# A change to a kernel

A Trainium2 kernel in Tile for eight cores. Each change is traced through the code before it is run; then its result is given, and at the end why.

## The inputs

From the reference program:

~~~python
kernel_name = 'mk_adj_resnorm_d2_adj_256_fabafa'
def setup_float32(seed: int = 0):
    np.random.seed(seed)
    _w = jnp.asarray
    def _rec_inputs():
        import jax
        import jax.numpy as jnp
        _gk = jax.random.key(0)
        x = -0.0002928 + 1 * jax.random.normal(jax.random.fold_in(_gk, 1), (16, 1024, 256), jnp.float32)
        _a = jax.random.bernoulli(jax.random.fold_in(_gk, 2), 0.03125, (1024, 1024))
        _a = jnp.logical_or(_a, jnp.swapaxes(_a, -1, -2))
        _a = jnp.logical_or(_a, jnp.eye(1024, dtype=bool))
        _af = _a.astype(jnp.float32)
        _af = _af * jax.random.uniform(jax.random.fold_in(_gk, 3), (1024, 1024), jnp.float32, 0.05, 5.06092)
        adj = _af
        return x, adj
    x, adj = _rec_inputs()
    def _L0_gnn_setup():
        import jax, jax.numpy as jnp
        import numpy as np
        HEADS = 4
        key = jax.random.key(0)
        k1, k2, k3 = jax.random.split(key, 3)
        B, N, C = (16, 1024, 256)
        x = jax.random.normal(k1, (B, N, C), dtype=jnp.float32)
        para = jnp.ones((1, C, 32, 32), dtype=jnp.float32)
        adj = jax.random.normal(k2, (N, N), dtype=jnp.float32)
        kv_w = jax.random.normal(k3, (C, 2 * C), dtype=jnp.float32) * 0.02
        return {'x': x, 'para': para, 'adj': adj, 'kv_w': kv_w}
    _L0_gnn_all = _L0_gnn_setup()
    _L0_gnn_in = {k: v for k, v in _L0_gnn_all.items() if k in ('para', 'kv_w', )}
    del _L0_gnn_all
    def _L1_gnn_setup():
        import jax, jax.numpy as jnp
        import numpy as np
        EPS = 1e-05
        def _batchnorm(x, gamma, beta):
            mu = jnp.mean(x, axis=0)
            var = jnp.var(x, axis=0)
            return (x - mu) * jax.lax.rsqrt(var + EPS) * gamma + beta
        key = jax.random.key(0)
        ks = jax.random.split(key, 4)
        b, n, d, h, o = (32, 2048, 256, 512, 256)
        features = jax.random.normal(ks[0], (b, n, d), dtype=jnp.float32)
        A = jax.random.uniform(ks[1], (n, n), dtype=jnp.float32)
        lim1 = float(np.sqrt(6.0 / (d + h)))
        W1 = jax.random.uniform(ks[2], (h, d), minval=-lim1, maxval=lim1, dtype=jnp.float32)
        b1 = jnp.zeros((h,), jnp.float32)
        lim2 = float(np.sqrt(6.0 / (h + o)))
        W2 = jax.random.uniform(ks[3], (o, h), minval=-lim2, maxval=lim2, dtype=jnp.float32)
        b2 = jnp.zeros((o,), jnp.float32)
        g1 = jnp.ones((h,), jnp.float32)
        be1 = jnp.zeros((h,), jnp.float32)
        g2 = jnp.ones((o,), jnp.float32)
        be2 = jnp.zeros((o,), jnp.float32)
        return {'features': features, 'A': A, 'W1': W1, 'b1': b1, 'g1': g1, 'be1': be1, 'W2': W2, 'b2': b2, 'g2': g2, 'be2': be2}
    _L1_gnn_all = _L1_gnn_setup()
    _L1_gnn_in = {k: v for k, v in _L1_gnn_all.items() if k in ('W1', 'b1', 'g1', 'be1', 'W2', 'b2', 'g2', 'be2', )}
    del _L1_gnn_all
    return {
        "x": x,
        "adj": adj,
        "L0_gnn_para": _L0_gnn_in["para"],
        "L0_gnn_kv_w": _L0_gnn_in["kv_w"],
        "L1_gnn_W1": _L1_gnn_in["W1"],
        "L1_gnn_b1": _L1_gnn_in["b1"],
        "L1_gnn_g1": _L1_gnn_in["g1"],
        "L1_gnn_be1": _L1_gnn_in["be1"],
        "L1_gnn_W2": _L1_gnn_in["W2"],
        "L1_gnn_b2": _L1_gnn_in["b2"],
        "L1_gnn_g2": _L1_gnn_in["g2"],
        "L1_gnn_be2": _L1_gnn_in["be2"],
    }
def setup_inputs():
    return {k: jnp.asarray(v).astype(jnp.bfloat16) for k, v in setup_float32(0).items()}
~~~

## The kernel

This version passes the check below. Parts that the changes do not touch are left out, as marked.

~~~python
from contextlib import ExitStack
import numpy as np
from concourse import bass, dve_ops, mybir
from concourse.kernels.custom_comms.operand import DstId, remote_transfer
from concourse.libnrt import (
    TRN2_NUM_CORES_PER_NODE,
    PhysicalAddress,
    get_dma_mask_from_physical,
    logical_to_physical_core_id,
)
from concourse.masks import make_identity
NODE = TRN2_NUM_CORES_PER_NODE
BF = mybir.dt.bfloat16
F32 = mybir.dt.float32
ACT = mybir.ActivationFunctionType
ALU = mybir.AluOpType
AX = mybir.AxisListType
B = 2
N = 1024
C = 256
T = 8
H = 4
HD = 64
HID = 512
EPS = 1e-5
FMAX = 3.4028234e38
DEN_LO, DEN_HI = 1e-20, 1e30
SM_SCALE = 1.0 * (1.0 + 1e-6) / (np.sqrt(HD) + 1e-6)
PIECES = (2, 2, 4, 4, 4)
WARM1 = 18
BUDGET, BUDGET1 = 520, 640
FILL = 700
def input_shard_spec():
    return {"x": (("core_a", "core_b", "hbm"), None, None)}
def kernel(tc, ins, outs):
# ... lines 36 to 38 left out
    ET = mybir.EngineType
    with tc.sbuf_pool(name="keep", bufs=1) as keep, ExitStack() as pstack, ExitStack() as astack:
# ... lines 41 to 43 left out
        def misc(shape=(128, 512)):
            return psm.tile(list(shape), F32, name="misc")
        def xtile():
            return psx.tile([128, 2, 512], F32, name="X")
        def otile():
            return pso.tile([128, 2, 512], F32, name="O")
        ident = keep.tile([128, 128], BF, name="ident")
        make_identity(nc, ident[:])
        eps_t = keep.tile([128, 1], F32, name="eps_t")
        nc.vector.memset(eps_t[:], EPS)
        x1 = keep.tile([128, B, T, C], BF, name="x1")
        W1T = keep.tile([128, 2, HID], BF, name="W1T")
        W2T = keep.tile([128, 4, C], BF, name="W2T")
        g1 = keep.tile([128, 4], BF, name="g1")
        be1 = keep.tile([128, 4], BF, name="be1")
        g2 = keep.tile([128, 2], BF, name="g2")
        be2 = keep.tile([128, 2], BF, name="be2")
        hraw = keep.tile([128, 4, B, N], BF, name="hraw")
        st1 = keep.tile([128, 4, 5, 3], F32, name="st1")
        nc.gpsimd.memset(st1[:], float(N))
        with tc.sbuf_pool(name="early", bufs=1) as ep, tc.sbuf_pool(name="work", bufs=2) as wp:
            xs = ep.tile([128, B, T, C], BF, name="xs")
            xT = ep.tile([128, B, 2, N], BF, name="xT")
            adj = ep.tile([128, T, N], BF, name="adj")
            AT = ep.tile([128, T, N], BF, name="AT")
            para = ep.tile([128, 2, N], BF, name="para")
            kvw = ep.tile([128, 2, 2 * C], BF, name="kvw")
            kT = ep.tile([128, B, 2, N], BF, name="kT")
            qT = ep.tile([128, B, 2, N], BF, name="qT")
            va = ep.tile([128, B, T, H, HD + 1], BF, name="va")
            att = ep.tile([128, B, T, C], BF, name="att")
            fs = ep.tile([128, B, T, C], BF, name="fs")
            aggT = ep.tile([128, B, 2, N], BF, name="aggT")
            drow = ep.tile([128, N], F32, name="drow")
            rec = ep.tile([128, B, 4, 2, 2, 2], F32, name="rec")
            nrec = B * 4 * 2 * 2 * 2
            okay = ep.tile([128, nrec], F32, name="okay")
            okn = ep.tile([128, 1], F32, name="okn")
            unsafe = ep.tile([1, 1], mybir.dt.int32, name="unsafe")
            nc.sync.dma_start_transpose(out=xT[:, 0, :, :], in_=x_d[0, :, :])
            nc.scalar.dma_start(out=kvw[:], in_=ins["L0_gnn_kv_w"].rearrange("(k p) o -> p k o", p=128))
            nc.scalar.dma_start(out=xs[:, 0, :, :], in_=x_d[0, :, :].rearrange("(t p) c -> p t c", p=128))
            av = adj_d.rearrange("(t p) m -> p t m", p=128)
            for i in range(4):
                nc.sync.dma_start(out=adj[:, 2 * i : 2 * i + 2, :], in_=av[:, 2 * i : 2 * i + 2, :])
            nc.sync.dma_start_transpose(out=xT[:, 1, :, :], in_=x_d[1, :, :])
            nc.sync.dma_start(
                out=para[:], in_=ins["L0_gnn_para"].rearrange("a (k p) h w -> p (a k) (h w)", p=128)
# ... lines 92 to 103 left out
            invc = ep.tile([128, 128], BF, name="invc")
            nc.vector.memset(invc[:], 1.0 / C)
            onec = ep.tile([128, 1], BF, name="onec")
            nc.vector.memset(onec[:], 1.0)
            warm = fs[:, 0, 0:2, :].rearrange("p t c -> p (t c)")
            nc.gpsimd.memset(warm, 0.0)
            mhalf = ep.tile([128, T], F32, name="mhalf")
            nc.vector.memset(mhalf[:], -0.5)
            ones_f = ep.tile([128, 128], F32, name="ones_f")
            nc.gpsimd.memset(ones_f[:], 1.0)
            nc.gpsimd.memset(va[:, :, :, :, HD : HD + 1], 1.0)
            cn = ep.tile([128, B, T], F32, name="cn")
            ncn = ep.tile([128, B, T], F32, name="ncn")
            nc1 = ep.tile([128, T], F32, name="nc1")
            crow, chalf, W = {}, {}, {}
            def utile(t):
                return hraw[:, t % 4, :, :].rearrange("p b n -> p (b n)").bitcast(F32)
            def mm(out_ap, lhsT, rhs, start, stop):
                nc.tensor.matmul(out_ap, lhsT=lhsT, rhs=rhs, start=start, stop=stop)
            def rowmean(ps_ap, b, hf):
                for k in range(2):
                    mm(ps_ap, invc[:], xT[:, b, k, hf * 512 : (hf + 1) * 512], k == 0, k == 1)
            def colmean(pc, b, neg):
                for t in range(T):
                    for k in range(2):
                        mm(
                            pc[:, t : t + 1], xT[:, b, k, t * 128 : (t + 1) * 128], invc[:, 0:1],
                            t == 0 and k == 0, t == T - 1 and k == 1,
                        )
                nc.vector.tensor_copy(cn[:, b, :], pc[:, 0:T])
                nc.vector.tensor_scalar(out=ncn[:, b, :], in0=pc[:, 0:T], scalar1=neg, scalar2=None, op0=ALU.mult)
            def q_evac(b, ct, n0, n1, ps_ap):
                nc.vector.custom_op(
                    dve_ops.TENSOR_MUL_SAT, out=qT[:, b, ct, n0:n1], in0=ps_ap, in1=para[:, ct, n0:n1], s0=FMAX, s1=0.0
                )
            def kT_mm(ps_ap, b, hp, n0, n1):
                for k in range(2):
                    mm(ps_ap, kvw[:, k, hp * 128 : (hp + 1) * 128], xT[:, b, k, n0:n1], k == 0, k == 1)
            def v_piece(b, t2):
                ps = misc((128, 2, C))
                for i in range(2):
                    for k in range(2):
                        mm(
                            ps[:, i, :], xT[:, b, k, (2 * t2 + i) * 128 : (2 * t2 + i + 1) * 128],
                            kvw[:, k, C : 2 * C], i == 0 and k == 0, i == 1 and k == 1,
                        )
                evac(va[:, b, 2 * t2 : 2 * t2 + 2, :, 0:HD], ps[:].rearrange("p t (h d) -> p t h d", h=H))
                yield 526
            def kT_piece(b, hp, hf):
                ps = misc()
                kT_mm(ps[:], b, hp, hf * 512, hf * 512 + 512)
                evac(kT[:, b, hp, hf * 512 : hf * 512 + 512], ps[:])
                yield 526
            def u0_abs(t):
                u = utile(t)
                nc.scalar.activation(out=u, in_=crow[0][:], func=ACT.Abs, bias=ncn[:, 0, t : t + 1])
                return u, -1.0, 0.0
            def u0_min(t):
                u = utile(t)
                nc.vector.scalar_tensor_tensor(
                    out=u, in0=crow[0][:], scalar=cn[:, 0, t : t + 1], in1=chalf[0][:], op0=ALU.min, op1=ALU.subtract
                )
                return u, 2.0, ncn[:, 0, t : t + 1]
            def w0_sig(u, sc, bias):
                sg = wp.tile([128, N], BF, name="sg", bufs=4)
                nc.scalar.activation(out=sg[:], in_=u, func=ACT.Sigmoid, scale=sc, bias=bias)
                return sg
            def w0_mult(t, sg, eng):
                W[0, t] = wp.tile([128, N], BF, name="W", bufs=9)
                eng.tensor_tensor(out=W[0, t][:], in0=sg[:], in1=adj[:, t, :], op=ALU.mult)
            U1 = {}
            def u1_tile(t, how):
                u = utile(t)
                if how == "pool":
                    nc.gpsimd.tensor_scalar(
                        out=u, in0=crow[1][:], scalar1=cn[:, 1, t : t + 1], scalar2=2.0, op0=ALU.min, op1=ALU.mult
                    )
                    nc.gpsimd.tensor_tensor(out=u, in0=u, in1=crow[1][:], op=ALU.subtract)
                    U1[t] = (u, 0.5, ncn[:, 1, t : t + 1])
                else:
                    nc.scalar.activation(out=u, in_=crow[1][:], func=ACT.Abs, bias=nc1[:, t : t + 1])
                    U1[t] = (u, -0.5, 0.0)
            deg = ep.tile([128, T], F32, name="deg")
            dinv = ep.tile([128, T], F32, name="dinv")
            nd = fs[:, 1, 0:4, :].rearrange("p t (a c) -> p (t a) c", a=2)
            ddm = aggT[:, 1, :, :].rearrange("p d n -> p (d n)").bitcast(F32).rearrange("p (t c) -> p t c", t=T)
            noti = ep.tile([128, 128], BF, name="noti")
            nc.gpsimd.tensor_scalar(out=noti[:], in0=ident[:], scalar1=-1.0, scalar2=1.0, op0=ALU.mult, op1=ALU.add)
            def diag_blocks():
                for t in range(T):
                    blk = AT[:, t, t * 128 : (t + 1) * 128]
                    nc.gpsimd.tensor_tensor(out=nd[:, t, :], in0=blk, in1=noti[:], op=ALU.mult)
                for t in range(T):
                    blk = AT[:, t, t * 128 : (t + 1) * 128]
                    nc.gpsimd.tensor_tensor(out=blk, in0=blk, in1=ident[:], op=ALU.add)
            def degrees():
                pd = misc()
                for t in range(T):
                    for k in range(T):
                        mm(pd[:, t : t + 1], adj[:, k, t * 128 : (t + 1) * 128], onec[:], t == 0 and k == 0, False)
                    for k in range(T):
                        src = nd[:, t, :] if k == t else AT[:, k, t * 128 : (t + 1) * 128]
                        mm(pd[:, t : t + 1], src, onec[:], False, t == T - 1 and k == T - 1)
                    yield 460
                nc.vector.tensor_scalar(out=deg[:], in0=pd[:, 0:T], scalar1=1.0, scalar2=None, op0=ALU.add)
                nc.gpsimd.tensor_tensor(out=dinv[:], in0=deg[:], in1=mhalf[:], op=ALU.pow)
                fill.extend([(0, None)] * 3 + [(1600, dinv_diagonals)])
            def dinv_diagonals():
                for t in range(T):
                    nc.vector.tensor_scalar(
                        out=ddm[:, t, :], in0=ident[:], scalar1=dinv[:, t : t + 1], scalar2=None, op0=ALU.mult
                    )
                dd_done.append(1)
            dd_done = []
            def drow_piece(hf):
                pr = misc()
                for i in range(4):
                    mm(pr[:, i * 128 : (i + 1) * 128], ones_f[:], ddm[:, 4 * hf + i, :], i == 0, i == 3)
                    if i % 2:
                        yield 500
                sl = slice(hf * 512, (hf + 1) * 512)
                nc.vector.tensor_copy(drow[:, sl], pr[:])
            def g1_piece(ct, hf):
                ps = misc()
                sl = slice(hf * 512, (hf + 1) * 512)
                for t in range(T):
                    mm(ps[:], xs[:, 1, t, ct * 128 : (ct + 1) * 128], W[1, t][:, sl], t == 0, t == T - 1)
                    if t % 2 == 1:
                        yield 526
                q_evac(1, ct, hf * 512, hf * 512 + 512, ps[:])
            def agg_mm(ps_ap, b, dt, nh, m0, m1):
                for mt in range(m0, m1):
                    mm(
                        ps_ap, fs[:, b, mt, dt * 128 : (dt + 1) * 128], AT[:, mt, nh * 512 : (nh + 1) * 512],
                        mt == 0, mt == T - 1,
                    )
            def agg_evac(b, dt, nh, ps_ap):
                sl = slice(nh * 512, (nh + 1) * 512)
                nc.vector.tensor_tensor(out=aggT[:, b, dt, sl], in0=ps_ap, in1=drow[:, sl], op=ALU.mult)
            def agg_piece(b, dt, nh):
                ps = misc()
                for m in range(0, T, 2):
                    agg_mm(ps[:], b, dt, nh, m, m + 2)
                    yield 526
                agg_evac(b, dt, nh, ps[:])
            def h_mm(ps_ap, b, ht, nh):
                for k in range(2):
                    mm(ps_ap, W1T[:, k, ht * 128 : (ht + 1) * 128], aggT[:, b, k, nh * 512 : (nh + 1) * 512], k == 0, k == 1)
            def h_piece(b, ht, nh):
                ps = misc()
                h_mm(ps[:], b, ht, nh)
                sl = slice(nh * 512, (nh + 1) * 512)
                evac(hraw[:, ht, b, sl], ps[:])
                yield 526
            hsum = ep.tile([128, 2, 4], F32, name="hsum")
            def h0_sums():
                for ht in range(4):
                    src = hraw[:, ht, 0, :]
                    for i, func in enumerate((ACT.Copy, ACT.Square)):
                        junk = wp.tile([128, N], BF, name="W", bufs=9)
                        nc.scalar.activation(out=junk[:], in_=src, func=func, accum_out=hsum[:, i, ht : ht + 1])
            def h0_stats():
                nc.vector.tensor_scalar(out=st1[:, :, 0, 1], in0=hsum[:, 0, :], scalar1=1.0 / N, scalar2=None, op0=ALU.mult)
                nc.vector.tensor_tensor(out=hsum[:, 0, :], in0=hsum[:, 0, :], in1=st1[:, :, 0, 1], op=ALU.mult)
                nc.vector.tensor_tensor(out=st1[:, :, 0, 2], in0=hsum[:, 1, :], in1=hsum[:, 0, :], op=ALU.subtract)
            def h1_stats(ht, nh, ps):
                nc.vector.bn_stats(st1[:, ht, 1 + 2 * nh : 3 + 2 * nh, :].rearrange("p a k -> p (a k)"), ps)
            def h_last(b, ht, nh):
                ps = bank()
                h_mm(ps[:], b, ht, nh)
                if b == 1:
                    h1_stats(ht, nh, ps[:])
                nc.scalar.copy(out=hraw[:, ht, b, nh * 512 : (nh + 1) * 512], in_=ps[:])
            def ln1_stats(b, nq):
                ts2 = slice(nq * 2, nq * 2 + 2)
                nc.vector.tensor_tensor(out=att[:, b, ts2, :], in0=att[:, b, ts2, :], in1=xs[:, b, ts2, :], op=ALU.add)
                s6 = wp.tile([128, 2, 6], F32, name="s6")
                mv = wp.tile([128, 2, 2], F32, name="mv")
                for i in range(2):
                    nc.vector.bn_stats(s6[:, i, :], att[:, b, nq * 2 + i, :])
                for i in range(2):
                    nc.vector.bn_aggr(mv[:, i, :], s6[:, i, :])
                return mv
            def ln1_apply(b, nq, dst, mv, sc, eng):
                for i in range(2):
                    t = nq * 2 + i
                    eng.tensor_scalar(
                        out=dst[:, b, t, :], in0=att[:, b, t, :], scalar1=mv[:, i, 0:1], scalar2=sc[:, i : i + 1],
                        op0=ALU.subtract, op1=ALU.mult,
                    )
            def ln1(b, nq):
                cell = {}
                def stats():
                    mv = cell["mv"] = ln1_stats(b, nq)
                    ve = wp.tile([128, 2], F32, name="ve")
                    nc.gpsimd.tensor_scalar(out=ve[:], in0=mv[:, :, 1], scalar1=EPS, scalar2=None, op0=ALU.add)
                    rs = cell["rs"] = wp.tile([128, 2], F32, name="rs")
                    nc.gpsimd.tensor_tensor(out=rs[:], in0=ve[:], in1=mhalf[:, 0:2], op=ALU.pow)
                    rd = cell["rd"] = wp.tile([128, 2], F32, name="rd")
                    nc.gpsimd.tensor_tensor(out=rd[:], in0=rs[:], in1=dinv[:, nq * 2 : nq * 2 + 2], op=ALU.mult)
                def apply():
                    ln1_apply(b, nq, fs, cell["mv"], cell["rd"], nc.vector)
                    ln1_apply(b, nq, x1, cell["mv"], cell["rs"], nc.gpsimd)
                return [(1250, stats), (0, None), (0, None), (520, apply)]
            def ln1_last(b, nq):
                mv = ln1_stats(b, nq)
                rs = wp.tile([128, 2], F32, name="rs")
                nc.scalar.activation(out=rs[:], in_=mv[:, :, 1], func=ACT.Sqrt, bias=eps_t[:, 0:1])
                nc.vector.reciprocal(rs[:], rs[:])
                rd = wp.tile([128, 2], F32, name="rd")
                nc.vector.tensor_tensor(out=rd[:], in0=rs[:], in1=dinv[:, nq * 2 : nq * 2 + 2], op=ALU.mult)
                ln1_apply(b, nq, fs, mv, rd, nc.vector)
                ln1_apply(b, nq, x1, mv, rs, nc.gpsimd)
            def check_sums():
                rv = rec[:].rearrange("p b q h j t -> p (b q h j t)")
                nc.vector.tensor_scalar(out=okay[:], in0=rv, scalar1=1.0 / DEN_HI, scalar2=None, op0=ALU.is_ge)
                nc.vector.scalar_tensor_tensor(
                    out=okay[:], in0=rv, scalar=1.0 / DEN_LO, in1=okay[:], op0=ALU.is_le, op1=ALU.mult
                )
                nc.vector.reduce_sum(out=okn[:], in_=okay[:], axis=AX.X)
            def check_total():
                ps = bank()
                mm(ps[0:1, 0:1], ones_f[:, 0:1], okn[:], True, True)
                nc.vector.tensor_scalar(
                    out=unsafe[:], in0=ps[0:1, 0:1], scalar1=-1.0, scalar2=float(128 * nrec), op0=ALU.mult, op1=ALU.add
                )
# ... lines 330 to 343 left out
            def redo_rows(b, t):
                scale = SM_SCALE * (2.0 if b == 0 else 1.0)
                qt = wp.tile([128, 2, 128], BF, name="qt")
                nc.vector.tensor_copy(qt[:], qT[:, b, :, bass.ds(t * 128, 128)])
                for h in range(H):
                    hp, j = h // 2, h % 2
                    pj = slice(j * 64, (j + 1) * 64)
                    mx = wp.tile([128, 2], F32, name="mx")
                    sh = wp.tile([128, 1], F32, name="sh")
                    halves = [bank() for _ in range(2)]
                    P = wp.tile([128, N], BF, name="sg", bufs=4)
# ... lines 355 to 367 left out
                    PT = wp.tile([128, N], BF, name="sg", bufs=4)
# ... lines 369 to 385 left out
                s6 = wp.tile([128, 2, 6], F32, name="s6")
                mv = wp.tile([128, 2, 2], F32, name="mv")
                rs = wp.tile([128, 2], F32, name="rs")
# ... lines 389 to 391 left out
                nc.vector.reciprocal(rs[:, 0:1], rs[:, 0:1])
                nc.vector.tensor_tensor(out=rs[:, 1:2], in0=rs[:, 0:1], in1=dinv[:, bass.ds(t, 1)], op=ALU.mult)
                for dst, i in ((x1, 0), (fs, 1)):
                    nc.vector.tensor_scalar(
                        out=dst[:, b, bass.ds(t, 1), :].rearrange("p a c -> p (a c)"), in0=row, scalar1=mv[:, 0, 0:1],
                        scalar2=rs[:, i : i + 1], op0=ALU.subtract, op1=ALU.mult,
                    )
            groups = [(b, 2 * h2 + i, hp) for b in range(B) for h2 in range(2) for hp in range(2) for i in range(2)]
            units = [g + (mp,) for g in groups for mp in range(4)]
            NU = len(units)
            Xs, Ps, Os = {}, {}, {}
            def S(u):
                b, nq, hp, mp = units[u]
                Xs[u] = xtile()
                for i in range(2):
                    mt = 2 * mp + i
                    for j in range(2):
                        pj = slice(j * 64, (j + 1) * 64)
                        mm(
                            Xs[u][:, j, i * 256 : (i + 1) * 256], kT[pj, b, hp, mt * 128 : (mt + 1) * 128],
                            qT[pj, b, hp, nq * 256 : (nq + 1) * 256], True, True,
                        )
            def EXP(u):
                Ps[u] = wp.tile([128, 2, 512], BF, name="P", bufs=6)
                nc.scalar.activation(
                    out=Ps[u][:], in_=Xs.pop(u)[:], func=ACT.Exp, scale=SM_SCALE * (2.0 if units[u][0] == 0 else 1.0)
                )
            def PV(u):
                b, nq, hp, mp = units[u]
                if (b, nq, hp, mp) == (0, 0, 0, 0) or (b == 1 and mp == 0):
                    Os[0] = otile()
                o, P = Os[0], Ps.pop(u)
                w_ = 4 * (HD + 1)
                r = rec[:, b, nq, hp, :, :]
                to = att[:, b, nq * 2 : nq * 2 + 2, hp * 128 : (hp + 1) * 128].rearrange("p t (j d) -> p j t d", j=2)
                if b == 0:
                    bank_ = (u // 4) % 2
                    for i in range(2):
                        for j in range(2):
                            for nt in range(2):
                                c0_ = (2 * j + nt) * (HD + 1)
                                mm(
                                    o[:, bank_, c0_ : c0_ + HD + 1], P[:, j, i * 256 + nt * 128 : i * 256 + (nt + 1) * 128],
                                    va[:, b, 2 * mp + i, 2 * hp + j, :],
                                    mp == 0 and i == 0 and j == 0 and nt == 0, mp == 3 and i == 1 and j == 1 and nt == 1,
                                )
                    sums = o[:, bank_, 0:w_].rearrange("p (j t d) -> p j t d", j=2, t=2)
                else:
                    for i in range(2):
                        for j in range(2):
                            for nt in range(2):
                                for half in range(2):
                                    pj = slice(half * 64, (half + 1) * 64)
                                    c0_ = (2 * j + nt) * (HD + 1)
                                    mm(
                                        o[:, half, c0_ : c0_ + HD + 1],
                                        P[pj, j, i * 256 + nt * 128 : i * 256 + (nt + 1) * 128],
                                        va[pj, b, 2 * mp + i, 2 * hp + j, :],
                                        mp == 0 and i == 0 and j == 0 and nt == 0,
                                        mp == 3 and i == 1 and j == 1 and nt == 1,
                                    )
                if mp == 3:
                    if b == 1:
                        ob = wp.tile([128, w_], F32, name="ob")
                        nc.vector.tensor_copy(ob[:], o[:, 1, 0:w_])
                        os_ = wp.tile([128, 2, 2, HD + 1], F32, name="os")
                        nc.vector.tensor_tensor(
                            out=os_[:].rearrange("p j t d -> p (j t d)"), in0=o[:, 0, 0:w_], in1=ob[:], op=ALU.add
                        )
                        sums = os_[:]
                    nc.vector.reciprocal(r, sums[:, :, :, HD])
                    nc.vector.tensor_tensor(
                        out=to, in0=sums[:, :, :, 0:HD], in1=r.unsqueeze(3).broadcast_to([128, 2, 2, HD]), op=ALU.mult
                    )
                    if hp == 1 and (b, nq) != (1, 3):
                        fill.extend(ln1(b, nq))
            ABS0, ORDER0 = (0, 3, 6), (0, 2, 1, 3, 5, 4, 6, 7)
            with tc.manual_schedule(engines={ET.PE, ET.Activation, ET.DVE}):
                nc.scalar.activation(out=nc1[:, 0:1], in_=eps_t[:], func=ACT.Sigmoid)
                wps = otile()
                cps = misc()
                for i in range(8):
                    mm(wps[:, 0, :], warm[:, 0:128], warm, i == 0, i == 7)
                colmean(cps, 0, -1.0)
                c0, k0 = xtile(), xtile()
                for hf in range(2):
                    rowmean(c0[:, hf, :], 0, hf)
                crow[0] = wp.tile([128, N], F32, name="crow", bufs=1)
                chalf[0] = wp.tile([128, N], F32, name="chalf", bufs=1)
                nc.scalar.copy(out=crow[0][:], in_=c0[:].rearrange("p h n -> p (h n)"))
                for hf in range(2):
                    kT_mm(k0[:, hf, :], 0, 0, hf * 512, hf * 512 + 512)
                wps = otile()
                for i in range(10):
                    mm(wps[:, 0, :], warm[:, 0:128], warm, i == 0, i == 9)
                u, sg = {}, {}
                u[0] = u0_abs(0)
                nc.vector.tensor_copy(kT[:, 0, 0, :], k0[:].rearrange("p h n -> p (h n)"))
                nc.vector.tensor_scalar(out=chalf[0][:], in0=crow[0][:], scalar1=0.5, scalar2=None, op0=ALU.mult)
                u[1] = u0_min(1)
                sg[0] = w0_sig(*u[0])
# ... lines 493 to 512 left out
                w0_mult(7, sg[7], nc.vector)
                ga = xtile()
                gb = [misc() for _ in range(2)]
                acc = [[ga[:, 0, :], ga[:, 1, :]], [gb[0][:], gb[1][:]]]
                for i, t in enumerate(ORDER0):
                    for ct in range(2):
                        for hf in range(2):
                            mm(
                                acc[ct][hf], xs[:, 0, t, ct * 128 : (ct + 1) * 128],
                                W[0, t][:, hf * 512 : (hf + 1) * 512], i == 0, i == T - 1,
# ... lines 523 to 528 left out
                evac_on_act = False
                def evac(out_ap, ps):
                    def on_act():
                        nc.scalar.copy(out=out_ap, in_=ps)
                    if evac_on_act and not act_jobs:
                        act_jobs.append(on_act)
                    else:
                        nc.vector.tensor_copy(out_ap, ps)
                def flush_act():
                    for j in act_jobs:
                        j()
                    act_jobs.clear()
                fill, act_jobs = [], []
                bg = []
                def mean1():
                    pc = misc()
                    colmean(pc, 1, -0.5)
                    nc.vector.tensor_scalar(out=nc1[:], in0=cn[:, 1, :], scalar1=-1.0, scalar2=None, op0=ALU.mult)
                    yield 400
                    crow[1] = wp.tile([128, N], F32, name="crow", bufs=1)
                    chalf[1] = wp.tile([128, N], F32, name="chalf", bufs=1)
                    for hf in range(2):
                        pc = misc()
                        sl = slice(hf * 512, hf * 512 + 512)
                        for k in range(2):
                            mm(pc[:], invc[:], xT[:, 1, k, sl], k == 0, k == 1)
                        nc.vector.tensor_copy(crow[1][:, sl], pc[:])
                        yield 526
                    nc.vector.tensor_scalar(out=chalf[1][:], in0=crow[1][:], scalar1=0.5, scalar2=None, op0=ALU.mult)
                for t2 in range(4):
                    bg.append((0, 2 * (t2 // 2), v_piece(0, t2)))
                bg.append((0, 4, mean1()))
                for hf in range(2):
                    bg.append((0, 4, kT_piece(0, 1, hf)))
                bg.append((4, 8, degrees()))
                for hf in range(2):
                    bg.append((0, 22, kT_piece(1, 0, hf)))
                for hf in range(2):
                    bg.append((14, 24, drow_piece(hf), lambda: dd_done))
                for t2 in range(4):
                    bg.append((10, 26, v_piece(1, t2)))
                for hf in range(2):
                    bg.append((24, 28 + 16 * hf, g1_piece(0, hf), lambda: len(w1_done) == T))
                    if hf == 0:
                        for h2 in range(2):
                            bg.append((24, 36, kT_piece(1, 1, h2)))
                    bg.append((24, 36 + 16 * hf, g1_piece(1, hf), lambda: len(w1_done) == T))
                for nh in range(2):
                    for dt in range(2):
                        bg.append((38, NU, agg_piece(0, dt, nh)))
                for nh in range(2):
                    for ht in range(4):
                        bg.append((38, NU, h_piece(0, ht, nh)))
                budget = 0.0
                def pull(u, add):
                    nonlocal budget
                    budget = min(budget + add, 1500)
                    while bg and (bg[0][1] <= u or (budget > 0 and bg[0][0] <= u)):
                        if len(bg[0]) > 3 and not bg[0][3]():
                            if bg[0][1] > u:
                                break
                            while not bg[0][3]():
                                f = fill.pop(0)[1]
                                if f:
                                    f()
                        try:
                            budget -= next(bg[0][2])
                        except StopIteration:
                            bg.pop(0)
                fbudget = 0.0
                def refill(add):
                    nonlocal fbudget
                    fbudget = min(fbudget + add, 2000)
                    while fill and fbudget > 0:
                        cost, f = fill.pop(0)
                        if f is None:
                            break
                        f()
                        fbudget -= cost
                def u1_half(t, hf):
                    sl = slice(hf * 512, (hf + 1) * 512)
                    if hf == 0:
                        U1[t] = (utile(t), 1.0, ncn[:, 1, t : t + 1])
                    nc.vector.scalar_tensor_tensor(
                        out=U1[t][0][:, sl], in0=crow[1][:, sl], scalar=cn[:, 1, t : t + 1], in1=chalf[1][:, sl],
                        op0=ALU.min, op1=ALU.subtract,
                    )
                    if hf == 1:
                        u1_done.add(t)
                def tanh1(t):
                    uu, sc, bias = U1[t]
                    TH[t] = wp.tile([128, N], F32, name="th")
                    nc.scalar.activation(out=TH[t][:], in_=uu, func=ACT.Tanh, scale=sc, bias=bias)
                    fill[:0] = [(660, lambda hf=hf: w1_half(t, hf)) for hf in range(2)]
                def w1_half(t, hf):
                    sl = slice(hf * 512, (hf + 1) * 512)
                    if hf == 0:
                        W[1, t] = wp.tile([128, N], BF, name="W", bufs=9)
                    nc.vector.scalar_tensor_tensor(
                        out=W[1, t][:, sl], in0=TH[t][:, sl], scalar=1.0, in1=adj[:, t, sl], op0=ALU.add, op1=ALU.mult
                    )
                    if hf == 1:
                        w1_done.add(t)
                TH, w1_done, u1_done = {}, set(), set()
                how1 = ("dve", "dve", "pool", "dve", "pool", "act", "pool", "dve")
                when1 = {10: 0, 12: 1, 14: 2, 16: 3, 18: 4, 20: 5, 24: 6, 26: 7}
                diag_blocks()
                for u in range(0, NU + 2, 2):
                    if u == NU:
                        break
                    if u in (6, 12, 16):
                        u1_tile({6: 2, 12: 4, 16: 6}[u], "pool")
                    t = when1.get(u + 4)
                    if t is not None and how1[t] == "dve":
                        fill[:0] = [(660, lambda t=t, hf=hf: u1_half(t, hf)) for hf in range(2)]
                    if u < NU:
                        EXP(u)
                    if u in when1:
                        t = when1[u]
                        if how1[t] == "act":
                            u1_tile(t, "act")
                        while not (how1[t] != "dve" or t in u1_done) or len(TH) - len(w1_done) > 1:
                            f = fill.pop(0)[1]
                            if f:
                                f()
# ... lines 654 to 660 left out
                    refill(2 * FILL)
                    pull(u, 2 * BUDGET if u < 28 else 2 * BUDGET1)
                    if u < NU:
                        EXP(u + 1)
# ... lines 665 to 670 left out
                flush_act()
                for _, f in fill:
                    if f:
                        f()
                PV(NU - 1)
                for i, e in enumerate(bg):
                    for _ in e[2]:
                        pass
# ... lines 679 to 684 left out
                astack.close()
                ps8 = pstack.enter_context(tc.psum_pool(name="ps8", bufs=8, reuse_waits="tile"))
                def bank(shape=(128, 512)):
                    return ps8.tile(list(shape), F32, name="bank")
                def keep_warm(n):
                    ps = bank()
                    for i in range(n):
                        mm(ps[:], ident[:], adj[:, 0, 0:512], i == 0, i == n - 1)
# ... lines 693 to 717 left out
        def exchange(st, nt, name):
            trip = keep.tile([128, nt, 3], F32, name=f"trip{name}")
# ... lines 720 to 722 left out
            slots = keep.tile([128, 8, nt, 3], F32, name=f"slots{name}")
# ... lines 724 to 729 left out
            gm = keep.tile([128, nt, 2], F32, name=f"gm{name}")
# ... lines 731 to 733 left out
        def scale_shift(gm, g, be, nt, name):
            sd = keep.tile([128, nt], F32, name=f"sd{name}")
            nc.scalar.activation(out=sd[:], in_=gm[:, :, 1], func=ACT.Sqrt, bias=eps_t[:, 0:1])
            nc.vector.reciprocal(sd[:], sd[:])
            s = keep.tile([128, nt], F32, name=f"s{name}")
            tn = keep.tile([128, nt], F32, name=f"t{name}")
            nc.vector.tensor_tensor(out=s[:], in0=sd[:], in1=g[:], op=ALU.mult)
            nc.vector.tensor_tensor(out=tn[:], in0=gm[:, :, 0], in1=s[:], op=ALU.mult)
            nc.vector.tensor_tensor(out=tn[:], in0=tn[:], in1=be[:], op=ALU.subtract)
            return s, tn
        gm1 = exchange(st1[:], 4, "a")
        s1, tn1 = scale_shift(gm1, g1, be1, 4, "a")
        with tc.sbuf_pool(name="late", bufs=1) as lp, tc.sbuf_pool(name="lw", bufs=4) as lw:
            npc = len(PIECES)
            off = [sum(PIECES[:i]) for i in range(npc)]
            near = [lp.tile([128, 3, PIECES[i], C], BF, name=f"near{i}") for i in range(npc)]
            far = [lp.tile([128, 4, PIECES[i], C], BF, name=f"far{i}") for i in range(npc)]
            hr = lp.tile([128, 4, B, N], BF, name="hr")
            oraw = lp.tile([128, 2, B * N], BF, name="oraw")
            yT = lp.tile([128, 2, B * N], BF, name="yT")
            fin = [lp.tile([128, PIECES[i], C], BF, name=f"fin{i}") for i in range(npc)]
            st2 = lp.tile([128, 2, 4, 6], F32, name="st2")
            hv = hraw[:].rearrange("p h b n -> p h (b n)")
            hrv = hr[:].rearrange("p h b n -> p h (b n)")
            t1 = keep.tile([128, 4], F32, name="t1")
# ... lines 759 to 798 left out
            ) as cc:
                with tc.manual_schedule(engines={ET.PE, ET.Activation, ET.DVE}):
                    def y_part(k0, k1, ot):
                        sl = slice(k0 * 256, k1 * 256)
                        nc.vector.tensor_scalar(
                            out=yT[:, ot, sl], in0=oraw[:, ot, sl], scalar1=s2[:, ot : ot + 1],
                            scalar2=tn2[:, ot : ot + 1], op0=ALU.mult, op1=ALU.subtract,
                        )
                    def y_rows(k):
                        for i in range(2):
                            for ot in range(2):
                                nc.tensor.matmul(
                                    pairs[k][:, i, ot * 128 : (ot + 1) * 128],
                                    lhsT=yT[:, ot, (2 * k + i) * 128 : (2 * k + i + 1) * 128], rhs=ident[:], start=False,
                                    stop=(i == 1 and ot == 1),
                                )
                    def stats(k):
                        s6 = lw.tile([128, 2, 6], F32, name="s6l")
                        mv = lw.tile([128, 2, 2], F32, name="mvl")
                        sd = lw.tile([128, 2], F32, name="sdl")
                        for i in range(2):
                            nc.vector.bn_stats(s6[:, i, :], pairs[k][:, i, :])
                        for i in range(2):
                            nc.vector.bn_aggr(mv[:, i, :], s6[:, i, :])
                        nc.scalar.activation(out=sd[:], in_=mv[:, :, 1], func=ACT.Sqrt, bias=eps_t[:, 0:1])
                        cell[k] = mv, sd
                    def apply(k):
# ... lines 826 to 828 left out
                        nm = lw.tile([128, 2], F32, name="nml")
# ... lines 830 to 875 left out
            def put(i, ranks):
                for r in ranks:
                    src = fin[i][:] if r == 0 else near[i][:, r - 1, :, :] if r < 4 else far[i][:, r - 4, :, :]
                    nc.sync.dma_start(out=ov[:, r, off[i] : off[i] + PIECES[i], :], in_=src)
# ... lines 880 to 890 left out
def recv_total(arm, ranks):
    lg0 = arm.logical % NODE - arm.logical % 8
    dst = logical_to_physical_core_id(lg0, arm.node_id_4, trn_type="TRN2")
    total = 0
    for r in ranks:
        src = logical_to_physical_core_id(lg0 + r, arm.node_id_4, trn_type="TRN2")
        total += bin(get_dma_mask_from_physical(src, dst)).count("1")
    return total
~~~

## The check

Each version is built for the chip and then run in the instruction-level simulator with its race detector on. The run must end, and the outputs must be finite and agree with the reference within bounds. A version can fail by a data race, a semaphore race, a deadlock, NaN or inf, wrong values, a read of memory that it has not written, or a refusal by the build. The simulator fills memory that was never written with NaN and refuses most reads of bytes that still belong to an earlier tile. Tile gives a tile its slot at its first write; tiles of one tag take their slots in the order in which the code first writes them, while other ready work may be reordered; a deadlock over slots is found when the kernel is built.

## Change 1, to the kernel above

~~~diff
--- before.py
+++ after.py
@@ -116,8 +116,11 @@
             ncn = ep.tile([128, B, T], F32, name="ncn")
             nc1 = ep.tile([128, T], F32, name="nc1")
             crow, chalf, W = {}, {}, {}
+            SLOT1 = (0, 1, 2, 0, 1, 3, 0, 1)
             def utile(t):
                 return hraw[:, t % 4, :, :].rearrange("p b n -> p (b n)").bitcast(F32)
+            def utile1(t):
+                return utile(SLOT1[t])
             def mm(out_ap, lhsT, rhs, start, stop):
                 nc.tensor.matmul(out_ap, lhsT=lhsT, rhs=rhs, start=start, stop=stop)
             def rowmean(ps_ap, b, hf):
@@ -141,14 +144,16 @@
                     mm(ps_ap, kvw[:, k, hp * 128 : (hp + 1) * 128], xT[:, b, k, n0:n1], k == 0, k == 1)
             def v_piece(b, t2):
                 ps = misc((128, 2, C))
+                v_mm(b, t2, ps)
+                evac(va[:, b, 2 * t2 : 2 * t2 + 2, :, 0:HD], ps[:].rearrange("p t (h d) -> p t h d", h=H))
+                yield 526
+            def v_mm(b, t2, ps):
                 for i in range(2):
                     for k in range(2):
                         mm(
                             ps[:, i, :], xT[:, b, k, (2 * t2 + i) * 128 : (2 * t2 + i + 1) * 128],
                             kvw[:, k, C : 2 * C], i == 0 and k == 0, i == 1 and k == 1,
                         )
-                evac(va[:, b, 2 * t2 : 2 * t2 + 2, :, 0:HD], ps[:].rearrange("p t (h d) -> p t h d", h=H))
-                yield 526
             def kT_piece(b, hp, hf):
                 ps = misc()
                 kT_mm(ps[:], b, hp, hf * 512, hf * 512 + 512)
@@ -173,7 +178,7 @@
                 eng.tensor_tensor(out=W[0, t][:], in0=sg[:], in1=adj[:, t, :], op=ALU.mult)
             U1 = {}
             def u1_tile(t, how):
-                u = utile(t)
+                u = utile1(t)
                 if how == "pool":
                     nc.gpsimd.tensor_scalar(
                         out=u, in0=crow[1][:], scalar1=cn[:, 1, t : t + 1], scalar2=2.0, op0=ALU.min, op1=ALU.mult
@@ -418,47 +423,33 @@
                 )
             def PV(u):
                 b, nq, hp, mp = units[u]
-                if (b, nq, hp, mp) == (0, 0, 0, 0) or (b == 1 and mp == 0):
+                if mp == 0:
                     Os[0] = otile()
                 o, P = Os[0], Ps.pop(u)
                 w_ = 4 * (HD + 1)
                 r = rec[:, b, nq, hp, :, :]
                 to = att[:, b, nq * 2 : nq * 2 + 2, hp * 128 : (hp + 1) * 128].rearrange("p t (j d) -> p j t d", j=2)
-                if b == 0:
-                    bank_ = (u // 4) % 2
-                    for i in range(2):
-                        for j in range(2):
-                            for nt in range(2):
+                for i in range(2):
+                    for j in range(2):
+                        for nt in range(2):
+                            for half in range(2):
+                                pj = slice(half * 64, (half + 1) * 64)
                                 c0_ = (2 * j + nt) * (HD + 1)
                                 mm(
-                                    o[:, bank_, c0_ : c0_ + HD + 1], P[:, j, i * 256 + nt * 128 : i * 256 + (nt + 1) * 128],
-                                    va[:, b, 2 * mp + i, 2 * hp + j, :],
-                                    mp == 0 and i == 0 and j == 0 and nt == 0, mp == 3 and i == 1 and j == 1 and nt == 1,
+                                    o[:, half, c0_ : c0_ + HD + 1],
+                                    P[pj, j, i * 256 + nt * 128 : i * 256 + (nt + 1) * 128],
+                                    va[pj, b, 2 * mp + i, 2 * hp + j, :],
+                                    mp == 0 and i == 0 and j == 0 and nt == 0,
+                                    mp == 3 and i == 1 and j == 1 and nt == 1,
                                 )
-                    sums = o[:, bank_, 0:w_].rearrange("p (j t d) -> p j t d", j=2, t=2)
-                else:
-                    for i in range(2):
-                        for j in range(2):
-                            for nt in range(2):
-                                for half in range(2):
-                                    pj = slice(half * 64, (half + 1) * 64)
-                                    c0_ = (2 * j + nt) * (HD + 1)
-                                    mm(
-                                        o[:, half, c0_ : c0_ + HD + 1],
-                                        P[pj, j, i * 256 + nt * 128 : i * 256 + (nt + 1) * 128],
-                                        va[pj, b, 2 * mp + i, 2 * hp + j, :],
-                                        mp == 0 and i == 0 and j == 0 and nt == 0,
-                                        mp == 3 and i == 1 and j == 1 and nt == 1,
-                                    )
                 if mp == 3:
-                    if b == 1:
-                        ob = wp.tile([128, w_], F32, name="ob")
-                        nc.vector.tensor_copy(ob[:], o[:, 1, 0:w_])
-                        os_ = wp.tile([128, 2, 2, HD + 1], F32, name="os")
-                        nc.vector.tensor_tensor(
-                            out=os_[:].rearrange("p j t d -> p (j t d)"), in0=o[:, 0, 0:w_], in1=ob[:], op=ALU.add
-                        )
-                        sums = os_[:]
+                    ob = wp.tile([128, w_], F32, name="ob")
+                    nc.vector.tensor_copy(ob[:], o[:, 1, 0:w_])
+                    os_ = wp.tile([128, 2, 2, HD + 1], F32, name="os")
+                    nc.vector.tensor_tensor(
+                        out=os_[:].rearrange("p j t d -> p (j t d)"), in0=o[:, 0, 0:w_], in1=ob[:], op=ALU.add
+                    )
+                    sums = os_[:]
                     nc.vector.reciprocal(r, sums[:, :, :, HD])
                     nc.vector.tensor_tensor(
                         out=to, in0=sums[:, :, :, 0:HD], in1=r.unsqueeze(3).broadcast_to([128, 2, 2, HD]), op=ALU.mult
@@ -481,9 +472,12 @@
                 nc.scalar.copy(out=crow[0][:], in_=c0[:].rearrange("p h n -> p (h n)"))
                 for hf in range(2):
                     kT_mm(k0[:, hf, :], 0, 0, hf * 512, hf * 512 + 512)
-                wps = otile()
-                for i in range(10):
-                    mm(wps[:, 0, :], warm[:, 0:128], warm, i == 0, i == 9)
+                k1 = otile()
+                for hf in range(2):
+                    kT_mm(k1[:, hf, :], 0, 1, hf * 512, hf * 512 + 512)
+                vx = xtile()
+                for t2 in range(2):
+                    v_mm(0, t2, vx[:, t2, :].rearrange("p (t c) -> p t c", t=2))
                 u, sg = {}, {}
                 u[0] = u0_abs(0)
                 nc.vector.tensor_copy(kT[:, 0, 0, :], k0[:].rearrange("p h n -> p (h n)"))
@@ -515,6 +509,20 @@
                 gb = [misc() for _ in range(2)]
                 acc = [[ga[:, 0, :], ga[:, 1, :]], [gb[0][:], gb[1][:]]]
                 for i, t in enumerate(ORDER0):
+                    if i == 5:
+                        nc.scalar.copy(out=kT[:, 0, 1, :], in_=k1[:].rearrange("p h n -> p (h n)"))
+                        nc.scalar.copy(
+                            out=va[:, 0, 0:4, :, 0:HD], in_=vx[:].rearrange("p a (t h d) -> p (a t) h d", t=2, h=H)
+                        )
+                        pc = otile()[:, 0, 0:T]
+                        colmean(pc, 1, -0.5)
+                        nc.vector.tensor_scalar(out=nc1[:], in0=cn[:, 1, :], scalar1=-1.0, scalar2=None, op0=ALU.mult)
+                        c1 = otile()
+                        for hf in range(2):
+                            rowmean(c1[:, hf, :], 1, hf)
+                        crow[1] = wp.tile([128, N], F32, name="crow", bufs=1)
+                        chalf[1] = wp.tile([128, N], F32, name="chalf", bufs=1)
+                        nc.scalar.copy(out=crow[1][:], in_=c1[:].rearrange("p h n -> p (h n)"))
                     for ct in range(2):
                         for hf in range(2):
                             mm(
@@ -540,39 +548,21 @@
                     act_jobs.clear()
                 fill, act_jobs = [], []
                 bg = []
-                def mean1():
-                    pc = misc()
-                    colmean(pc, 1, -0.5)
-                    nc.vector.tensor_scalar(out=nc1[:], in0=cn[:, 1, :], scalar1=-1.0, scalar2=None, op0=ALU.mult)
-                    yield 400
-                    crow[1] = wp.tile([128, N], F32, name="crow", bufs=1)
-                    chalf[1] = wp.tile([128, N], F32, name="chalf", bufs=1)
-                    for hf in range(2):
-                        pc = misc()
-                        sl = slice(hf * 512, hf * 512 + 512)
-                        for k in range(2):
-                            mm(pc[:], invc[:], xT[:, 1, k, sl], k == 0, k == 1)
-                        nc.vector.tensor_copy(crow[1][:, sl], pc[:])
-                        yield 526
-                    nc.vector.tensor_scalar(out=chalf[1][:], in0=crow[1][:], scalar1=0.5, scalar2=None, op0=ALU.mult)
-                for t2 in range(4):
-                    bg.append((0, 2 * (t2 // 2), v_piece(0, t2)))
-                bg.append((0, 4, mean1()))
-                for hf in range(2):
-                    bg.append((0, 4, kT_piece(0, 1, hf)))
-                bg.append((4, 8, degrees()))
+                for t2 in range(2, 4):
+                    bg.append((0, t2, v_piece(0, t2)))
                 for hf in range(2):
                     bg.append((0, 22, kT_piece(1, 0, hf)))
+                bg.append((2, 22, degrees()))
+                for t2 in range(4):
+                    bg.append((6, 24, v_piece(1, t2)))
                 for hf in range(2):
-                    bg.append((14, 24, drow_piece(hf), lambda: dd_done))
-                for t2 in range(4):
-                    bg.append((10, 26, v_piece(1, t2)))
+                    bg.append((12, 26, drow_piece(hf), lambda: dd_done))
                 for hf in range(2):
-                    bg.append((24, 28 + 16 * hf, g1_piece(0, hf), lambda: len(w1_done) == T))
+                    bg.append((18, 29 + 15 * hf, g1_piece(0, hf), lambda: len(w1_done) == T))
                     if hf == 0:
                         for h2 in range(2):
-                            bg.append((24, 36, kT_piece(1, 1, h2)))
-                    bg.append((24, 36 + 16 * hf, g1_piece(1, hf), lambda: len(w1_done) == T))
+                            bg.append((18, 36, kT_piece(1, 1, h2)))
+                    bg.append((18, 36 + 16 * hf, g1_piece(1, hf), lambda: len(w1_done) == T))
                 for nh in range(2):
                     for dt in range(2):
                         bg.append((38, NU, agg_piece(0, dt, nh)))
@@ -608,7 +598,7 @@
                 def u1_half(t, hf):
                     sl = slice(hf * 512, (hf + 1) * 512)
                     if hf == 0:
-                        U1[t] = (utile(t), 1.0, ncn[:, 1, t : t + 1])
+                        U1[t] = (utile1(t), 1.0, ncn[:, 1, t : t + 1])
                     nc.vector.scalar_tensor_tensor(
                         out=U1[t][0][:, sl], in0=crow[1][:, sl], scalar=cn[:, 1, t : t + 1], in1=chalf[1][:, sl],
                         op0=ALU.min, op1=ALU.subtract,
@@ -630,14 +620,15 @@
                     if hf == 1:
                         w1_done.add(t)
                 TH, w1_done, u1_done = {}, set(), set()
-                how1 = ("dve", "dve", "pool", "dve", "pool", "act", "pool", "dve")
-                when1 = {10: 0, 12: 1, 14: 2, 16: 3, 18: 4, 20: 5, 24: 6, 26: 7}
+                how1 = ("act", "dve", "pool", "dve", "dve", "pool", "dve", "dve")
+                when1 = {2: 0, 4: 1, 6: 2, 8: 3, 10: 4, 12: 5, 14: 6, 16: 7}
+                nc.vector.tensor_scalar(out=chalf[1][:], in0=crow[1][:], scalar1=0.5, scalar2=None, op0=ALU.mult)
+                u1_tile(2, "pool")
+                u1_tile(5, "pool")
                 diag_blocks()
                 for u in range(0, NU + 2, 2):
                     if u == NU:
                         break
-                    if u in (6, 12, 16):
-                        u1_tile({6: 2, 12: 4, 16: 6}[u], "pool")
                     t = when1.get(u + 4)
                     if t is not None and how1[t] == "dve":
                         fill[:0] = [(660, lambda t=t, hf=hf: u1_half(t, hf)) for hf in range(2)]
~~~

### Trace

1. The diff, hunk by hunk.
 - `SLOT1` and `utile1`: image-1 scratch picks `hraw` slots 0,1,2,0,1,3,0,1.
 - `v_mm` is split out of `v_piece`.
 - `u1_tile` uses `utile1`.
 - `PV`: b == 0 takes the two-half form; one O tile per group.
 - Prologue: ten warm matmuls become `k1` (tag O) and `vx` (tag X).
 - `i == 5`: ACT evacuates `k1` and `vx`; `colmean`, `rowmean` of image 1, `crow[1]`.
 - `bg`: `mean1`, the first two `v_piece`s and `kT_piece(0,1,·)` go; windows move.
 - `u1_half` uses `utile1`.
 - `how1`, `when1` move eight units earlier; pool tiles 2 and 5 are issued before the loop.

2. Scratch slots. Does a later `u1` tile overwrite one before its Tanh? Slot 0: t=0 is written at u=2 by ACT and consumed by the Tanh there; t=3 is put in `fill` at u=4 and consumed at u=8; t=6 comes at u=10, consumed at u=14. Slot 1: t=1 spans u=0 to 4, t=4 spans 6 to 10, t=7 spans 12 to 16. Slots 2 and 3 hold only t=2 and t=5. Every successor is queued after the predecessor's Tanh. The first image-1 writes follow all image-0 sigmoids, since `w0_mult(7, ...)` precedes them. The real `hraw` content starts with `h_piece`, window 38.

3. `v_mm` into `vx`. `vx[:, t2, :].rearrange("p (t c) -> p t c", t=2)` is one 512-float bank; start falls on its first matmul, stop on its last. t2 = 0, 1 fill va tiles 0 to 3. The ACT copy merges `(a t)` with strides 512 and 256, which is regular. It writes fp32 PSUM to bf16 SBUF, which ACT may do. The ones column `HD` is not touched.

4. `PV` for b == 0. Rows 0:64 and 64:128 are different row tiles; do they meet in a bank? `o[:, half, ...]` gives each half its own bank, so the bank rule that the Trainium skill's PSUM page states for row tiles is kept. Each half opens with i=j=nt=0 at mp 0 and clears only its own bank; later columns find clear bits and overwrite, then accumulate. The 260 columns fit in 512. `ob` copies bank 1, then the add takes one PSUM and one SBUF input. That is legal for VectorE, which may take one PSUM tensor.

5. PSUM slots and a cycle. `c0`, `k0`, `vx`, `ga` take tag X in that order. With two slots, `vx` waits for the ACT copy of `c0`, issued earlier, and `ga` for the DVE copy of `k0`, earlier too. `k1` follows the first `wps`. At i == 5, `pc` waits for the ACT copy of `k1`; that copy stands behind the sigmoids, which do not need the later PE work. `c1` then waits for the two DVE reads of `pc`; ahead of them stand `w0_mult`s fed by ACT. No edge returns to the blocked PE instruction. The open accumulations in `ga` and `gb` are in other banks. The pool sizes are left out, but the count of tiles live together (two X, one O, two misc) is no larger than before.

6. `crow[1]` with bufs=1. All readers of `crow[0]` precede it. ACT writes it, then DVE writes `chalf[1]` before the loop, before the first `u1_half(1)` at u=0. `nc1` and `cn[:, 1]` are written by then; `ncn` holds -0.5 times the mean, as the Tanh bias expects. The act form for t=0 uses `nc1[:, 0:1]`, rewritten over the dummy sigmoid.

7. First units: are va and kT written in time? At u=0, budget 1040 pulls `v_piece(0,2)` and `v_piece(0,3)`, leaving -12. PV(2) comes later, because the old code already needed `pull(0)` before PV(0). kT for hp=1 is complete before the loop and needed from unit 8.

8. `degrees` had deadline 8 and now 22; does `ln1(0,0)` read `dinv` first? u=2: two kT pieces, budget -24. u=4: three yields, -364. u=6: two, -244. u=8: two, -124. u=10: 916, the eighth yield leaves 456 and the tail runs, writing `dinv`. `ln1(0,0)` is appended at PV(11), after that. Program order is right.

9. `fill` and the `th` tiles. Before each Tanh the loop pops until `len(TH) - len(w1_done)` is at most 1, so with two slots the older tile's reader is already issued. Every t with "dve" is queued four units ahead; at u=8 the forced pops take u4a, u4b, u3b, and the list is not empty. At u=14 the pops take t=7 and t=6. W[1,t] slots beyond the ninth come from W[0], whose matmuls precede the loop.

10. `g1_piece(0,0)` had deadline 28 and now 29; with u even it is forced only at 30. Could S(32) be issued before `qT` is written? The diagonals: after the w1 halves at u=16 the first None goes, then u=18 and 20, and `dinv_diagonals` runs at u=22. `pull(22)` has 1500: drow piece 0 completes, piece 1 starts, leaving 0. u=24: 1040, piece 1 ends, two g1 yields, -512. u=26: two more, -524. u=28: 756, the generator ends and `q_evac` is issued. That is the pull at which the old deadline forced it, so S(32) sees it. Columns 512 up keep deadline 44.

11. `agg_piece(0, ...)` reads `fs`; are image-0 applies earlier? On the same counting, stats for nq 0 run at u=22, apply 0 and stats 1 at 28, apply 1 and stats 2 at 32, apply 2 and stats 3 at 36, apply 3 at u=40, where `refill` precedes `pull`. `bg` reaches agg at u=40 with 1072: tiles 0 to 5 are read then, and 6 and 7 at u=42. The margin is small but the writes come first. `drow` is complete by u=24.

12. Left-out lines (the S and PV positions, lines 523 to 528) are not guessed at; their old constraints still hold by steps 7 and 10.

13. Weighing: no step ends in a fault. The riskiest new access is `agg_mm` reading `fs[:, 0, 6:8]` with no guard, closed by `ln1_apply(b, nq, fs, ...)` reached in the refill at u=40, two units before. Next is `qT` for S(32), closed at `pull(28)`. The forecast is a pass, with the unguarded program order as the remaining doubt.

Verdict before the run: it passes the check (chance of passing: 80 in 100).

### Result

The version passed the check.

## Why change 1 passed

A near version read memory that it had not written, or went out of bounds:

~~~text
concourse.bass_interp.WorkerFailure: Worker process crashed during simulation: 1 (exit code 1), 2 (exit code 1), 3 (exit code 1), 4 (exit code 1), 5 (exit code 1), 6 (exit code 1), 7 (exit code 1), 8 (exit code 1)
Worker 1 raised RuntimeError: Attempt to read data for sbuf tensor chalf_335 (id: 64) accessed memory that's potentially conflicting with
- chalf_222 (line 471, id: 46)
(The other workers' errors are in this exception's `raised`, and on stderr.)
~~~

From that version to this one:

~~~diff
--- before.py
+++ after.py
@@ -623,14 +623,5 @@
                 how1 = ("act", "dve", "pool", "dve", "dve", "pool", "dve", "dve")
                 when1 = {2: 0, 4: 1, 6: 2, 8: 3, 10: 4, 12: 5, 14: 6, 16: 7}
-                fill.append(
-                    (
-                        620,
-                        lambda: nc.vector.tensor_scalar(
-                            out=chalf[1][:], in0=crow[1][:], scalar1=0.5, scalar2=None, op0=ALU.mult
-                        ),
-                    )
-                )
-                for hf in range(2):
-                    fill.append((660, lambda hf=hf: u1_half(1, hf)))
+                nc.vector.tensor_scalar(out=chalf[1][:], in0=crow[1][:], scalar1=0.5, scalar2=None, op0=ALU.mult)
                 u1_tile(2, "pool")
                 u1_tile(5, "pool")
~~~

The easiest place to break was `chalf[1]`. It has tag `chalf` with `bufs=1`, so it takes over the bytes of `chalf[0]` and holds nothing until it is written. Its first readers are the two `u1_half(1, hf)` calls. At u=0, `when1.get(u + 4)` gives t=1, `how1[1]` is "dve", and `fill[:0] = ...` puts both halves at the head of `fill`. The first `refill(2 * FILL)` has 1400 and issues both at 660 each.

This version issues `nc.vector.tensor_scalar(out=chalf[1][:], in0=crow[1][:], ...)` directly, before the loop, so the write comes first in the code.

The near version only did `fill.append` of that write, followed by its own two halves. The unchanged loop then prepended two more halves, so the queue began with readers and the write was third. The message fits: a read of `chalf_335` met bytes still conflicting with `chalf_222`, the image-0 tile.

The deciding rule is stated under "The check", and the message fits it: a tile gets its slot at its first write, and most reads of bytes still belonging to an earlier tile are refused. The prepend order is in the code.

On a chip. No chip run of this version is shown, and a pass in the simulator leaves that open.

The trace in hindsight. The forecast was right. Step 6 decided it: it places the DVE write of `chalf[1]` before the loop and before the first `u1_half(1)` at u=0, the order that the near version lost. Step 13 ranked `fs` and `qT` as riskier.

One detail of step 1 is false: `when1` does not move every tile eight units earlier. Tiles 6 and 7 go from 24 and 26 to 14 and 16, which is ten units; the other six move eight. Nothing later rests on it, because steps 2 and 9 use the printed units. Recounting gives `degrees` ending at u=10, `dinv_diagonals` at u=22, 756 at `pull(28)`, 1072 at u=40, and `apply` for nq 3 in the refill at u=40, ahead of the reads of tiles 6 and 7 at u=42.

Step 5 rested on unseen pool sizes, step 2 on an unseen `tanh1` call, and steps 7, 8 and 10 on unseen places of `S` and `PV`. The pass settles these doubts for the simulator only.

To carry over. When a tile's first write moves into a work queue, check whether later code puts that tile's readers at the head of the same queue; with `bufs=1` such a reader meets the earlier tile's bytes.
